# A change to a kernel

A Trainium2 kernel in raw Bass. Each change is traced through the code before it is run; then its result is given, and at the end why.

## The inputs

The reference program's inputs, by name, type and shape:

~~~text
x: float32 [128, 64, 128]
ctx_1024: float32 [128, 64, 128]
mask_BxS2_if0: int32 [128, 64]
mask_1x1xSxS2_if1: int32 [1, 1, 64, 64]
L0_attn_Wq: float32 [128, 128]
L0_attn_bq: float32 [128]
L0_attn_Wk: float32 [128, 128]
L0_attn_bk: float32 [128]
L0_attn_Wv: float32 [128, 128]
L0_attn_bv: float32 [128]
L0_attn_dist_emb: float32 [255, 8]
L0_attn_Wo: float32 [128, 128]
L0_attn_bo: float32 [128]
L0_attn_ln_gamma: float32 [128]
L0_attn_ln_beta: float32 [128]
L0_xattn_Wk: float32 [128, 128]
L0_xattn_bk: float32 [128]
L0_xattn_Wv: float32 [128, 128]
L0_xattn_bv: float32 [128]
L0_xattn_Wq: float32 [128, 128]
L0_xattn_bq: float32 [128]
L0_xattn_Woff: float32 [80, 128]
L0_xattn_boff: float32 [80]
L0_xattn_Wo: float32 [128, 128]
L0_xattn_bo: float32 [128]
L0_ffn_w1: float32 [8, 128, 64]
L0_ffn_b1: float32 [8, 64]
L0_ffn_w2: float32 [8, 64, 128]
L0_ffn_b2: float32 [8, 128]
L0_ffn_centroids: float32 [8, 128]
L0_ffn_w_route: float32 [8, 128]
L1_attn_Wq: float32 [256, 128]
L1_attn_Wkv_down: float32 [64, 128]
L1_attn_Wk_up: float32 [256, 64]
L1_attn_Wv_up: float32 [256, 64]
L1_attn_Wo: float32 [128, 256]
L1_xattn_Wq: float32 [128, 128]
L1_xattn_bq: float32 [128]
L1_xattn_Wk: float32 [128, 128]
L1_xattn_bk: float32 [128]
L1_xattn_Wv: float32 [128, 128]
L1_xattn_bv: float32 [128]
L1_xattn_Wo: float32 [128, 128]
L1_xattn_bo: float32 [128]
L1_ffn_gate_W: float32 [128, 8]
L1_ffn_gate_b: float32 [8]
L1_ffn_expert_W: float32 [8, 128, 128]
L1_ffn_expert_b: float32 [8, 128]
~~~

## The kernel

This version passes the check below. Parts that the changes do not touch are left out, as marked.

~~~python
from contextlib import ExitStack
import concourse.bass as bass
from concourse import mybir
F32 = mybir.dt.float32
F16 = mybir.dt.float16
BF16 = mybir.dt.bfloat16
I32 = mybir.dt.int32
ALU = mybir.AluOpType
ACT = mybir.ActivationFunctionType
AX = mybir.AxisListType.X
B, S, D = 128, 64, 128
P = 128
TILES = B * S // P
G = 2
TURNS = TILES // G
H16, D8 = 16, 8
H8, D32 = 8, 32
NK = 5
HP = H16 // 2
NS = HP * NK * 2
LAT = 64
E = 8
WIN = 2 * S - 1
R8 = float(D8) ** -0.5
R32 = float(D32) ** -0.5
NEG = -1e9 * float(D8) ** 0.5
EPS_LN = 1e-5
QT = 4
M_SLOTS = 4
UNITS = 512
SIGNALS = {}
# ... lines 32 to 48 left out
def psum_plan():
    plan = {"M": {}, "S": {}}
    for stage in STAGES:
        for g in range(G):
            for kind, name in STAGE_USES[stage]:
                d = plan[kind]
                n = M_SLOTS if kind == "M" else 2
                before = list(d)[len(d) - n] if len(d) >= n else None
                d[(name, g)] = (len(d) % n, len(d) // n, before)
    return plan
def attention_stages(l):
    return [f"{l}_A", f"{l}_B", f"{l}_C", f"{l}_D", f"{l}_E", f"{l}_F", f"{l}_G"]
STAGES = (attention_stages("a0") + [f"g0_{n}" for n in "ABCDEFGH"] + [f"f0_{n}" for n in "ABCDE"]
          + ["a1_A", "a1_L"] + attention_stages("a1")[1:] + attention_stages("a2") + ["f1_A", "f1_B"])
STAGE_USES = {}
# ... lines 64 to 91 left out
READ_BY = {"a0_scores": "a0_summed", "a1_scores": "a1_shifted", "a2_scores": "a2_where", "a1_lat": "a1_latent",
# ... lines 93 to 100 left out
ONEHOT_BY = "AVAVAAVAVA"
# ... lines 102 to 105 left out
def spread(ap, axis, n):
    u = ap.unsqueeze(axis)
    shape = list(u.shape)
    shape[axis] = n
    return u.broadcast_to(shape)
def decoder_kernel(nc, A, out):
    tok = lambda a: a.rearrange("b s d -> (b s) d").rearrange("(t p) d -> t p d", p=P)
    x_t, ctx_t, out_t = tok(A["x"]), tok(A["ctx"]), tok(out)
    rel = nc.dram_tensor("rel_scores", [B, S, H16, S], F32, kind="Internal").ap()
    rel_t = rel.rearrange("b l h r -> (b l) (h r)").rearrange("(t p) n -> t p n", p=P)
    with ExitStack() as ctx:
        def sb(name, shape, dt=F32, c=ctx):
            return c.enter_context(nc.sbuf_tensor(name, shape, dt))
        def sem(name):
            return ctx.enter_context(nc.semaphore(name))
        psS = ctx.enter_context(nc.psum_tensor("psS", [P, 2, 2 * UNITS], F32))
        psM = ctx.enter_context(nc.psum_tensor("psM", [P, M_SLOTS, UNITS], F32))
        loaded_weights = sem("loaded_weights")
        prepared = sem("prepared")
        x4_loaded = sem("x4_loaded")
        rel_stored = sem("rel_stored")
        tiles_loaded = sem("tiles_loaded")
        out_stored = sem("out_stored")
        sig = {n: sem(n) for n in SIGNALS}
        m_full = [sem(f"m_full{i}") for i in range(M_SLOTS)]
        s_full = [sem(f"s_full{i}") for i in range(2)]
        dve_step = sem("dve_step")
        pool_step = sem("pool_step")
        turn_sems = range(sig[next(iter(SIGNALS))].num, pool_step.num + 1)
        W = {}
        for name, a in A.items():
            if name in ("x", "ctx") or name.startswith("rel_") or name.startswith("bc_"):
                continue
            W[name] = sb("w_" + name, list(a.shape), a.dtype)
        for name, a in A.items():
            if name.startswith("bc_"):
                W[name] = sb("w_" + name, [P, a.shape[-1]])
        c_normT = sb("c_normT", [P, 2 * E])
        lens = sb("lens", [P, TILES])
        lens_inv = sb("lens_inv", [P, TILES])
        lens_pos = sb("lens_pos", [P, TILES])
        mask01 = sb("mask01", [P, S])
        maskneg = sb("maskneg", [P, S])
        mhalf = sb("mhalf", [P, 1])
        n_loads = len(W) + sum(1 for n in W if n.startswith("bc_") and A[n].shape[0] == 2) + 1
        ident = W["ident"]
        with ExitStack() as c0:
            cn = sb("cn", [E, P], c=c0)
            cn2 = sb("cn2", [E, P], c=c0)
            css = sb("css", [E, 4], c=c0)
            lrow = sb("lrow", [P, 2], c=c0)
            maskf = sb("maskf", [P, S], c=c0)
            lsel = sb("lsel", [P, 2, TILES], c=c0)
            m2 = sb("m2", [P, S], I32, c=c0)
            with nc.Block() as block:
                @block.sync
                def _(sp):
                    for name, w in W.items():
                        a = A[name]
                        if name.startswith("bc_"):
                            rows = a.shape[0]
                            for i in range(rows):
                                n = P // rows
                                sp.dma_start(w[i * n:(i + 1) * n, :],
                                             a[i:i + 1, :].broadcast_to([n, a.shape[1]])).then_inc(loaded_weights, 16)
                        else:
                            sp.dma_start(w[:], a).then_inc(loaded_weights, 16)
                    sp.dma_start(m2[S:P, :], A["mask_ss"]).then_inc(loaded_weights, 16)
                @block.vector
                def _(dve):
                    steps = [0]
                    def link(ins):
                        steps[0] += 1
                        ins.then_inc(dve_step, 1)
                        dve.wait_ge(dve_step, steps[0])
                    dve.wait_ge(loaded_weights, 16 * n_loads)
                    link(dve.memset(mhalf[:, :], -0.5))
                    link(dve.tensor_tensor(W["bc_off"][:, :], W["bc_off"][:, :], W["bc_ref"][:, :], ALU.add))
                    link(dve.tensor_copy(m2[0:S, :], W["mask_ss"][:, :]))
                    link(dve.tensor_scalar(mask01[:, :], m2[:, :], 0.0, None, ALU.not_equal))
                    link(dve.tensor_scalar(maskneg[:, :], mask01[:, :], -1.0, -NEG, ALU.add, ALU.mult))
                    link(dve.tensor_scalar(maskf[:, :], W["mask_bs"][:, :], -1.0, 1.0, ALU.mult, ALU.add))
                    link(dve.tensor_reduce(lrow[:, 0:1], maskf[:, :], AX, ALU.add))
                    link(dve.tensor_scalar(lrow[:, 1:2], lrow[:, 0:1], -1.0, None, ALU.add))
                    for p in range(2):
                        dve.tensor_scalar(lsel[:, p, :], W["seq_of_tile"][:, p * TILES:(p + 1) * TILES], lrow[:, 1:2],
                                          None, ALU.mult).then_inc(prepared, 1)
                    link(dve.tensor_tensor(cn2[:, :], W["centroids"][:, :], W["centroids"][:, :], ALU.mult))
                    dve.tensor_reduce(css[:, 0:1], cn2[:, :], AX, ALU.add).then_inc(prepared, 1)
                    dve.wait_ge(m_full[0], 1)
                    link(dve.tensor_copy(lens[:, :], psM[:, 0, 0:TILES]))
                    link(dve.reciprocal(lens_inv[:, :], lens[:, :]))
                    link(dve.tensor_scalar(lens_pos[:, :], lens[:, :], 0.0, None, ALU.max))
                    dve.wait_ge(pool_step, 1)
                    link(dve.tensor_scalar(css[:, 2:3], css[:, 1:2], 1e12, None, ALU.min))
                    dve.tensor_scalar(cn[:, :], W["centroids"][:, :], css[:, 2:3], None, ALU.mult).then_inc(prepared, 1)
                    dve.wait_ge(m_full[1], 1)
                    link(dve.tensor_copy(c_normT[:, 0:E], psM[:, 1, 0:E]))
                    link(dve.tensor_copy(c_normT[:, E:2 * E], W["w_routeT"][:, :]))
                @block.gpsimd
                def _(pool):
                    pool.wait_ge(prepared, 3)
                    pool.wait_ge(dve_step, 1)
                    pool.tensor_tensor(css[:, 1:2], css[:, 0:1], mhalf[0:E, :], ALU.pow).then_inc(pool_step, 1)
                @block.tensor
                def _(pe):
                    pe.wait_ge(prepared, 2)
                    pe.wait_ge(loaded_weights, 16 * n_loads)
                    for p in range(2):
                        mm = pe.matmul(psM[S * p:S * p + S, 0, 0:TILES], W["ones64"][:, :], lsel[:, p, :],
                                       start=True, stop=True)
                    mm.then_inc(m_full[0], 1)
                    pe.wait_ge(prepared, 4)
                    pe.transpose(psM[:, 1, 0:E], cn[:, :], ident[0:E, 0:E]).then_inc(m_full[1], 1)
            nc.all_engine_barrier(sems_to_clear=turn_sems)
        with ExitStack() as c1:
            q_all = sb("q_all", [P, B * S], c=c1)
            k_all = sb("k_all", [P, B * S], c=c1)
            e_fwd = sb("e_fwd", [P, H16, WIN], c=c1)
            e_rev = sb("e_rev", [P, H16, WIN], c=c1)
            with ExitStack() as c2:
                x4 = sb("x4", [P, QT, D], c=c2)
                xT4 = sb("xT4", [P, QT * P], c=c2)
                emb = sb("emb", [P, 2, WIN], c=c2)
                with nc.Block() as block:
                    @block.sync
                    def _(sp):
                        sp.dma_start(emb[:, 0, :], A["rel_fwd"]).then_inc(loaded_weights, 16)
                        sp.dma_start(emb[:, 1, :], A["rel_rev"]).then_inc(loaded_weights, 16)
                    @block.vector
                    def _(dve):
                        dve.wait_ge(loaded_weights, 16 * (n_loads + 2))
                        for h in range(H16):
                            dve.tensor_scalar(e_fwd[:, h, :], emb[:, 0, :], W["head16"][:, h:h + 1], None, ALU.mult)
                            dve.tensor_scalar(e_rev[:, h, :], emb[:, 1, :], W["head16"][:, h:h + 1], None, ALU.mult)
                with nc.Fori(0, TILES // QT) as it:
                    with nc.Block() as block:
                        @block.sync
                        def _(sp):
                            sp.dma_start(x4[:, :, :], x_t[bass.ds(it * QT, QT)].rearrange("g p d -> p g d")).then_inc(
                                x4_loaded, 16)
                        @block.tensor
                        def _(pe):
                            pe.wait_ge(x4_loaded, it * 16 + 16)
                            for g in range(QT):
                                mm = pe.transpose(psM[:, 0, g * P:(g + 1) * P], x4[:, g, :], ident[:, :])
                            mm.then_inc(m_full[0], 1)
                            pe.wait_ge(sig["a0_xT"], 1)
                            pe.matmul(psM[:, 1, :], W["a0_wq"][:, :], xT4[:, :], start=True, stop=True).then_inc(m_full[1], 1)
                            pe.matmul(psM[:, 2, :], W["a0_wk"][:, :], xT4[:, :], start=True, stop=True).then_inc(m_full[2], 1)
                        @block.scalar
                        def _(act):
                            act.wait_ge(m_full[0], 1)
                            act.copy(xT4[:, :], psM[:, 0, :]).then_inc(sig["a0_xT"], 1)
                            act.wait_ge(m_full[1], 1)
                            act.activation(q_all[:, bass.ds(it * UNITS, UNITS)], psM[:, 1, :], ACT.Identity,
                                           bias=W["a0_bq"][:, 0:1])
                        @block.vector
                        def _(dve):
                            dve.wait_ge(m_full[2], 1)
                            dve.tensor_scalar(k_all[:, bass.ds(it * UNITS, UNITS)], psM[:, 2, :], W["a0_bk"][:, 0:1],
                                              None, ALU.add)
                    nc.all_engine_barrier(sems_to_clear=turn_sems)
            with ExitStack() as c2:
                rbuf = [sb(f"rbuf{i}", [P, S, 2, S], c=c2) for i in range(2)]
                q_l = q_all[:, :].rearrange("p (b s) -> p s b", s=S)
                k_r = k_all[:, :].rearrange("p (b s) -> p s b", s=S)
                CH = 4
                NCH = S // CH
                banks = [psM[:, i, :] for i in range(M_SLOTS)] + [psS[:, i // 2, (i % 2) * UNITS:(i % 2 + 1) * UNITS] for i in range(4)]
                k_full, q_full, k_free, q_free = (sig[n] for n in list(SIGNALS)[:4])
                with nc.Fori(0, HP // 2) as it:
                    with nc.Block() as block:
                        @block.tensor
                        def _(pe):
                            for j in range(2):
                                hp = (it * 2 + j) * 2
                                for c in range(NCH):
                                    n = j * NCH + c
                                    if n >= 4:
                                        pe.wait_ge(k_free, n - 3)
                                    for i in range(CH):
                                        r = c * CH + i
                                        mm = pe.matmul(banks[n % 4][:, i * P:(i + 1) * P], k_r[:, r, :],
                                                       e_fwd[:, bass.ds(hp, 2), S - 1 - r:2 * S - 1 - r], start=True, stop=True)
                                    mm.then_inc(k_full, 1)
                                for c in range(NCH):
                                    n = j * NCH + c
                                    if n >= 4:
                                        pe.wait_ge(q_free, n - 3)
                                    for i in range(CH):
                                        l = c * CH + i
                                        mm = pe.matmul(banks[4 + n % 4][:, i * P:(i + 1) * P], q_l[:, l, :],
                                                       e_rev[:, bass.ds(hp, 2), S - 1 - l:2 * S - 1 - l], start=True, stop=True)
                                    mm.then_inc(q_full, 1)
                        @block.scalar
                        def _(act):
                            for j in range(2):
                                for c in range(NCH):
                                    n = j * NCH + c
                                    act.wait_ge(k_full, n + 1)
                                    src = banks[n % 4].rearrange("p (r h l) -> p r h l", h=2, l=S)
                                    for h in range(2):
                                        ins = act.copy(rbuf[j][:, :, h, c * CH:(c + 1) * CH].rearrange("p l r -> p r l"), src[:, :, h, :])
                                    ins.then_inc(k_free, 1)
                        @block.vector
                        def _(dve):
                            for j in range(2):
                                dve.wait_ge(k_free, (j + 1) * NCH)
                                for c in range(NCH):
                                    n = j * NCH + c
                                    dve.wait_ge(q_full, n + 1)
                                    part = rbuf[j][:, c * CH:(c + 1) * CH, :, :].rearrange("p l h r -> p (l h r)")
                                    dve.tensor_tensor(part, banks[4 + n % 4], part, ALU.add).then_inc(q_free, 1)
                        @block.sync
                        def _(sp):
                            for j in range(2):
                                for c in range(NCH // 2):
                                    sp.wait_ge(q_free, j * NCH + 2 * c + 2)
                                    sp.dma_start(
                                        rel[:, 2 * c * CH:2 * (c + 1) * CH, bass.ds((it * 2 + j) * 2, 2), :],
                                        rbuf[j][:, 2 * c * CH:2 * (c + 1) * CH, :, :]).then_inc(rel_stored, 16)
                            sp.wait_ge(rel_stored, (it + 1) * (16 * NCH))
                    nc.all_engine_barrier(sems_to_clear=turn_sems)
        plan = psum_plan()
        def gs(name, shape, dt=F32):
            return [sb(f"{name}{g}", shape, dt) for g in range(G)]
        x_in = gs("x_in", [P, D])
        c_in = gs("c_in", [P, D])
        rel_in = gs("rel_in", [P, H16 * S])
        xT = gs("xT", [P, P])
        cT = gs("cT", [P, P + 1])
# ... lines 338 to 343 left out
        v32 = gs("v32", [P, 2, H8 // 2, 2, D32 + 1])
        probs = gs("probs", [P, H16 * S])
        probsT = gs("probsT", [P, HP, P])
        rmax = gs("rmax", [P, H16])
        att = gs("att", [P, 2 * P])
        attT = gs("attT", [P, 2, P])
# ... lines 350 to 365 left out
        kvc = gs("kvc", [P, 3, UNITS], BF16)
        table = gs("table", [P, 3, 2, UNITS], BF16)
        small = gs("small", [P, 3, NS])
        hT = gs("hT", [P, UNITS])
# ... lines 370 to 374 left out
        def after(eng, name, g, k=None):
            per = SIGNALS[name]
            eng.wait_ge(sig[name], g * per + (per if k is None else k))
        def await_reader(pe, use):
            name, g = use
            who = READ_BY[name]
            if isinstance(who, tuple):
                after(pe, who[0], g, who[1])
            else:
                after(pe, who, g)
        def fullM(eng, name, g):
            s, n, _ = plan["M"][(name, g)]
            eng.wait_ge(m_full[s], n + 1)
            return psM[:, s, :]
        def takeM(pe, name, g):
            s, _, before = plan["M"][(name, g)]
            if before:
                await_reader(pe, before)
            return psM[:, s, :], m_full[s]
        def fullS(eng, name, g):
            s, n, _ = plan["S"][(name, g)]
            eng.wait_ge(s_full[s], n + 1)
            return psS[:, s, :]
        def takeS(pe, name, g):
            s, _, before = plan["S"][(name, g)]
            if before:
                await_reader(pe, before)
            return psS[:, s, :], s_full[s]
        heads_of = {"a0": (H16, D8), "a1": (H8, D32), "a2": (H16, D8)}
        x_of = {"a0": x_in, "g0": x_a, "f0": x_b, "a1": x_a, "a2": x_b, "f1": x_a}
        x_to = {"a0": x_a, "g0": x_b, "f0": x_a, "a1": x_b, "a2": x_a, "f1": x_out}
        x_ready = {"g0": "a0_x", "f0": "g0_x", "a1": "f0_x", "a2": "a1_x", "f1": "a2_x"}
        wo_of = {"a0": "a0_wo", "g0": "g0_wo", "a1": "a1_wo", "a2": "a2_wo"}
        with nc.Block() as block:
            @block.vector
            def _(dve):
                for g in range(G):
                    dve.memset(v16[g][:], 0.0).then_inc(dve_step, 1)
                    dve.memset(v32[g][:], 0.0).then_inc(dve_step, 1)
                    dve.wait_ge(dve_step, 2 * g + 2)
                    for p in range(2):
                        r = slice(S * p, S * p + S)
                        dve.memset(v16[g][r, :, :, p, D8:D8 + 1], 1.0)
                        dve.memset(v32[g][r, :, :, p, D32:D32 + 1], 1.0)
                    dve.memset(idx[g][:, :, 80:81], 1.0)
                    dve.memset(cT[g][:, P:P + 1], 0.0)
            @block.gpsimd
            def _(pool):
                for g in range(G):
                    pool.memset(table[g][:], 0.0)
            @block.sync
            def _(sp):
                for g in range(G):
                    for dst, src in ((x_in, x_t), (c_in, ctx_t), (rel_in, rel_t)):
                        sp.dma_start(dst[g][:, :], src[g]).then_inc(tiles_loaded, 16)
        nc.all_engine_barrier(sems_to_clear=turn_sems)
        with nc.Fori(0, TURNS) as it:
            with nc.Block() as block:
                @block.sync
                def _(sp):
                    for g in range(G):
                        after(sp, "a0_x", g)
                        nt = ((it + 1) % TURNS) * G + g
                        for dst, src in ((x_in, x_t), (c_in, ctx_t), (rel_in, rel_t)):
                            sp.dma_start(dst[g][:, :], src[bass.ds(nt, 1)].rearrange("o p d -> (o p) d")).then_inc(tiles_loaded, 16)
                    for g in range(G):
                        after(sp, "out_x", g)
                        sp.dma_start(out_t[bass.ds(it * G + g, 1)].rearrange("o p d -> (o p) d"), x_out[g][:, :]).then_inc(
                            out_stored, 16)
                @block.tensor
                def _(pe):
                    def transpose_x(l, g):
                        if l in x_ready:
                            after(pe, x_ready[l], g)
                        elif g == 0:
                            pe.wait_ge(tiles_loaded, (it + 1) * (16 * 3 * G))
                        ps, full = takeM(pe, f"{l}_xT", g)
                        mm = pe.transpose(ps[:, 0:P], x_of[l][g][:, :], ident[:, :])
                        if l == "a0":
                            mm = pe.transpose(ps[:, P:2 * P], c_in[g][:, :], ident[:, :])
                        mm.then_inc(full, 1)
                    def qkv(l, g):
# ... lines 457 to 460 left out
                        if l == "a1":
                            after(pe, "a1_latent", g)
                            for c in range(2):
                                pe.matmul(ps[:, c * P:(c + 1) * P], W["a1_wq"][:, c * P:(c + 1) * P], xT[g][:, :],
                                          start=True, stop=True)
                                mm = pe.matmul(ps[:, (2 + c) * P:(3 + c) * P], W["a1_wk"][:, c * P:(c + 1) * P],
                                               latT[g][:, :], start=True, stop=True)
                            vin, vw, vk = latT[g], W["a1_wv"], 2 * S
                        else:
                            kin = xT[g][:, :] if l == "a0" else cT[g][:, 0:P]
                            pe.matmul(ps[:, 0:P], W[f"{l}_wq"][:, :], xT[g][:, :], start=True, stop=True)
                            mm = pe.matmul(ps[:, P:2 * P], W[f"{l}_wk"][:, :], kin, start=True, stop=True)
                            vin, vw, vk = (xT if l == "a0" else cT)[g], W[f"{l}_wv"], S
                        mm.then_inc(full, 1)
# ... lines 475 to 480 left out
                    def scores(l, g):
                        after(pe, f"{l}_masked", g)
                        ps, full = takeS(pe, f"{l}_scores", g)
                        for b in range(2):
                            for c in range(2 if l == "a1" else 4):
                                lhs = (qk_sb[g] if l == "a1" else qm[g])[:, c, b * S:(b + 1) * S]
                                rhs = kbd[g][:, c if l == "a1" else 0, b, :, :].rearrange("p h r -> p (h r)")
                                mm = pe.matmul(ps[b * S:(b + 1) * S, c * 256:(c + 1) * 256], lhs, rhs, start=True, stop=True)
                        mm.then_inc(full, 1)
                    def transpose_probs(l, g):
                        after(pe, f"{l}_probs", g)
                        for c in range(1 if l == "a1" else 2):
                            ps, full = takeM(pe, f"{l}_pT{c}", g)
                            for i in range(4):
                                n = 4 * c + i
                                mm = pe.transpose(ps[:, i * P:(i + 1) * P], probs[g][:, n * P:(n + 1) * P], ident[:, :])
                            mm.then_inc(full, 1)
# ... lines 498 to 512 left out
                    def transpose_ctx(l, g):
                        after(pe, f"{l}_ctx", g)
                        ps, full = takeM(pe, f"{l}_cT", g)
                        for c in range(2 if l == "a1" else 1):
                            mm = pe.transpose(ps[:, c * P:(c + 1) * P], att[g][:, c * P:(c + 1) * P], ident[:, :])
                        mm.then_inc(full, 1)
                    def project(l, g):
                        after(pe, f"{l}_ctxT", g)
                        ps, full = takeM(pe, f"{l}_o", g)
                        n = 2 if l == "a1" else 1
                        for c in range(n):
                            mm = pe.matmul(ps[:, 0:D], attT[g][:, c, :], W[wo_of[l]][:, c * D:(c + 1) * D],
                                           start=(c == 0), stop=(c == n - 1))
                        mm.then_inc(full, 1)
                    def latent(g):
                        after(pe, "a1_xT", g)
                        ps, full = takeM(pe, "a1_lat", g)
                        pe.matmul(ps[0:LAT, 0:P], W["a1_wkv"][:, :], xT[g][:, :], start=True, stop=True).then_inc(full, 1)
                    def sample_inputs(g):
                        after(pe, "g0_xT", g)
                        ps, full = takeM(pe, "g0_q", g)
                        pe.matmul(ps[:, 0:P], W["g0_wq"][:, :], xT[g][:, :], start=True, stop=True)
                        pe.matmul(ps[:, P:2 * P], xT[g][:, :], W["g0_wq"][:, :], start=True, stop=True).then_inc(full, 1)
                        ps, full = takeM(pe, "g0_kv", g)
                        dst = ps.rearrange("p (b n e w) -> p b e n w", b=2, n=HP, e=2)
# ... lines 538 to 543 left out
                    def offsets(g):
                        after(pe, "g0_qT", g)
                        ps, full = takeM(pe, "g0_off", g)
                        pe.matmul(ps[:, 0:NS], qk_sb[g][:, 0, :], W["g0_woff"][:, :], start=True, stop=True).then_inc(full, 1)
                    def transpose_idx(g):
                        after(pe, "g0_idx", g)
                        ps, full = takeM(pe, "g0_idxT", g)
                        for c in range(2):
                            mm = pe.transpose(ps[0:81, c * P:(c + 1) * P], idx[g][:, c, :], ident[:, :])
                        mm.then_inc(full, 1)
                    def spread_idx(g):
                        after(pe, "g0_idxT", g)
                        for u in range(10):
                            ps, full = takeM(pe, f"g0_eq{u}", g)
                            for i in range(4):
                                half, n = divmod(4 * u + i, 20)
                                mm = pe.matmul(ps[:, i * P:(i + 1) * P], W["spread"][:, n * P:(n + 1) * P],
                                               idxT[g][:, half, :], start=True, stop=True)
                            mm.then_inc(full, 1)
# ... lines 563 to 577 left out
                    def router(g):
                        after(pe, "f0_xT", g)
                        ps, full = takeM(pe, "f0_lg", g)
                        pe.matmul(ps[:, 0:2 * E], xT[g][:, :], c_normT[:, :], start=True, stop=True).then_inc(full, 1)
                        ps, full = takeM(pe, "f0_h", g)
                        for c in range(4):
                            mm = pe.matmul(ps[:, c * P:(c + 1) * P], W["f0_w1"][:, c * P:(c + 1) * P], xT[g][:, :],
                                           start=True, stop=True)
                        mm.then_inc(full, 1)
                    def transpose_gates(g):
                        after(pe, "f0_gates", g)
                        ps, full = takeM(pe, "f0_gT", g)
                        pe.transpose(ps[0:E, 0:P], small[g][:, 0, 0:E], ident[:, :]).then_inc(full, 1)
                    def spread_gates(g):
                        after(pe, "f0_gatesT", g)
                        ps, full = takeM(pe, "f0_gb", g)
                        for c in range(4):
                            mm = pe.matmul(ps[:, c * P:(c + 1) * P], W["expert_rows"][:, c * P:(c + 1) * P],
                                           latT[g][0:E, :], start=True, stop=True)
                        mm.then_inc(full, 1)
                    def experts_out(g):
                        after(pe, "f0_gated", g)
                        ps, full = takeM(pe, "f0_o", g)
                        for c in range(4):
                            pe.matmul(ps[:, 0:D], hT[g][:, c * P:(c + 1) * P], W["f0_w2"][:, c * D:(c + 1) * D],
                                      start=(c == 0), stop=False)
                        pe.matmul(ps[:, 0:D], latT[g][0:E, :], W["f0_b2"][:, :], start=False, stop=True).then_inc(full, 1)
                    def experts1(g):
                        after(pe, "f1_xT", g)
                        ps, full = takeM(pe, "f1_gs", g)
                        pe.matmul(ps[:, 0:E], xT[g][:, :], W["f1_gw"][:, :], start=True, stop=True).then_inc(full, 1)
                        ps, full = takeS(pe, "f1_y", g)
                        for c in range(2):
                            o = ps[:, c * UNITS:(c + 1) * UNITS]
                            pe.matmul(o, xT[g][:, :], W["f1_w"][:, c * UNITS:(c + 1) * UNITS], start=True, stop=False)
                            mm = pe.matmul(o, W["ones_row"][:, :], W["f1_b"][:, c * UNITS:(c + 1) * UNITS], start=False, stop=True)
                        mm.then_inc(full, 1)
# ... lines 615 to 633 left out
                    def copy_xT(l, g):
                        ps = fullM(act, f"{l}_xT", g)
                        ins = act.copy(xT[g][:, :], ps[:, 0:P])
                        ins.then_inc(sig[f"{l}_xT"], 1)
                        if l == "a0":
                            ins = act.copy(cT[g][:, 0:P], ps[:, P:2 * P])
                            ins.then_inc(sig["a0_cT"], 1)
                            after(act, "a0_cT", g)
# ... lines 642 to 651 left out
                    def exponential(l, g):
                        n = heads_of[l][0] * S
                        after(act, f"{l}_shifted", g)
                        act.activation(probs[g][:, 0:n], probs[g][:, 0:n], ACT.Exp,
                                       scale=R32 if l == "a1" else R8).then_inc(sig[f"{l}_probs"], 1)
                    def copy_probsT(l, g):
                        ps = fullM(act, f"{l}_pT0", g)
                        act.copy(probsT[g][:, 0:4, :].rearrange("p n q -> p (n q)"), ps).then_inc(sig[f"{l}_probsT0"], 1)
                    def copy_ctxT(l, g):
                        ps = fullM(act, f"{l}_cT", g)
                        n = 2 if l == "a1" else 1
                        act.copy(attT[g][:, 0:n, :].rearrange("p c q -> p (c q)"), ps[:, 0:n * P]).then_inc(sig[f"{l}_ctxT"], 1)
                    def latent(g):
                        ps = fullM(act, "a1_lat", g)
                        act.copy(latT[g][:, :], ps[0:LAT, 0:P]).then_inc(sig["a1_latent"], 1)
                    def high_parts(g):
                        after(act, "g0_kv", g)
                        act.copy(kvc[g][:, 0, :], kv[g][:, :]).then_inc(sig["g0_hi"], 1)
                        after(act, "g0_rest", g)
                        act.copy(kvc[g][:, 1, :], kv[g][:, :]).then_inc(sig["g0_mid"], 1)
                    def hats(g):
                        after(act, "g0_dist", g)
                        act.activation(dist[g][:, :, :], dist[g][:, :, :], ACT.Abs).then_inc(sig["g0_hat"], 1)
                    def idxT_copy(g):
                        ps = fullM(act, "g0_idxT", g)
                        act.copy(idxT[g][:, :, :].rearrange("p c q -> p (c q)"), ps[0:81, 0:2 * P]).then_inc(sig["g0_idxT"], 1)
                    def onehots(g):
                        for u in range(10):
                            if ONEHOT_BY[u] == "A":
                                ps = fullM(act, f"g0_eq{u}", g)
                                act.activation(onehot[g][:, 4 * u:4 * u + 4, :].rearrange("p n q -> p (n q)"), ps,
                                               ACT.Relu).then_inc(sig["g0_onehotA"], 1)
                    def copy_samples(g):
                        for n in range(HP):
                            ps = fullM(act, f"g0_s{n}", g)
                            act.copy(samp[g][:, n * 10:(n + 1) * 10, :].rearrange("p n w -> p (n w)"), ps[:, 0:NK * 64]).then_inc(
                                sig["g0_sampled"], 1)
                    def sample_exp(g):
                        after(act, "g0_shifted", g)
                        act.activation(small[g][:, 1, :], small[g][:, 1, :], ACT.Exp, scale=0.5 * R8).then_inc(sig["g0_probs"], 1)
                    def logits(g):
                        ps = fullM(act, "f0_lg", g)
                        act.copy(small[g][:, 2, 0:2 * E], ps[:, 0:2 * E]).then_inc(sig["f0_logits"], 1)
                        ps = fullM(act, "f0_h", g)
                        for c in range(4):
                            act.activation(hT[g][:, c * P:(c + 1) * P], ps[:, c * P:(c + 1) * P], ACT.Gelu,
                                           bias=W["f0_b1"][:, c:c + 1]).then_inc(sig["f0_h"], 1)
                    def gate_exp(g):
                        after(act, "f0_shifted", g)
                        act.activation(small[g][:, 1, 0:E], small[g][:, 1, 0:E], ACT.Exp).then_inc(sig["f0_exp"], 1)
                    def gatesT(g):
                        ps = fullM(act, "f0_gT", g)
                        act.copy(latT[g][0:E, :], ps[0:E, 0:P]).then_inc(sig["f0_gatesT"], 1)
                    def gate1_exp(g):
                        after(act, "f1_shifted", g)
                        act.activation(small[g][:, 1, 0:E], small[g][:, 1, 0:E], ACT.Exp).then_inc(sig["f1_exp"], 1)
# ... lines 708 to 729 left out
                def _(dve):
                    steps = [0]
                    def link(ins):
                        steps[0] += 1
                        ins.then_inc(dve_step, 1)
                        dve.wait_ge(dve_step, steps[0])
                    def bc(name, n=D):
                        return W["bc_" + name][:, 0:n]
# ... lines 738 to 773 left out
                    def copy_probsT(l, g):
                        if l != "a1":
                            ps = fullM(dve, f"{l}_pT1", g)
                            dve.tensor_copy(probsT[g][:, 4:8, :], ps.rearrange("p (n q) -> p n q", n=4)).then_inc(
                                sig[f"{l}_probsT1"], 1)
                    def normalise(l, g):
                        heads, d = heads_of[l]
                        ps = fullM(dve, f"{l}_pv", g)
                        o = ps[:, 0:heads * (d + 1)].rearrange("p (h d) -> p h d", h=heads)
                        link(dve.reciprocal(rmax[g][:, 0:heads].unsqueeze(2), o[:, :, d:d + 1]))
                        dve.tensor_tensor(att[g][:, 0:heads * d].rearrange("p (h d) -> p h d", h=heads), o[:, :, 0:d],
                                          spread(rmax[g][:, 0:heads], 2, d), ALU.mult).then_inc(sig[f"{l}_ctx"], 1)
                    def norm(name, g, dst, done):
                        link(dve.bn_stats(stat[g][:, :], hbuf[g][:, :]))
                        dve.bn_aggr(mv[g][:, :], stat[g][:, :]).then_inc(sig[f"{name}_var"], 1)
                        after(dve, f"{name}_rstd", g)
                        return dve.tensor_scalar(dst, hbuf[g][:, :], mv[g][:, 0:1], rstd[g][:, 1:2], ALU.subtract, ALU.mult)
# ... lines 791 to 804 left out
                    def sample_inputs(g):
                        ps = fullM(dve, "g0_q", g)
                        dve.tensor_scalar(qk_sb[g][:, 0, :], ps[:, 0:P], W["g0_bq"][:, 0:1], None, ALU.add).then_inc(sig["g0_qT"], 1)
                        dve.tensor_tensor(q_tok[g][:, :], ps[:, P:2 * P], bc("g0_bq"), ALU.add).then_inc(sig["g0_qtok"], 1)
                        ps = fullM(dve, "g0_kv", g)
                        dve.tensor_tensor(kv[g][:, :].rearrange("p (n w) -> p n w", n=2 * HP), ps.rearrange("p (n w) -> p n w", n=2 * HP),
                                          bc("g0_bkv", UNITS).rearrange("p (n w) -> p n w", n=2 * HP), ALU.add).then_inc(sig["g0_kv"], 1)
                    def split_parts(g):
                        after(dve, "g0_hi", g)
                        dve.tensor_tensor(kv[g][:, :], kv[g][:, :], kvc[g][:, 0, :], ALU.subtract).then_inc(sig["g0_rest"], 1)
                        after(dve, "g0_mid", g)
                        link(dve.tensor_tensor(kvc[g][:, 2, :], kv[g][:, :], kvc[g][:, 1, :], ALU.subtract))
                        for p in range(2):
                            r = slice(S * p, S * p + S)
                            for part in range(3):
                                dve.tensor_copy(table[g][r, part, p, :], kvc[g][r, part, :]).then_inc(sig["g0_table"], 1)
                    def positions(g):
                        ps = fullM(dve, "g0_off", g)
                        dve.scalar_tensor_tensor(out=pos[g][:, :], in0=ps[:, 0:NS], scalar=W["query_pos"][:, 0:1],
                                                 in1=bc("off", NS), op0=ALU.add, op1=ALU.add).then_inc(sig["g0_pos"], 1)
                    def onehots(g):
                        for u in range(10):
                            if ONEHOT_BY[u] == "V":
                                ps = fullM(dve, f"g0_eq{u}", g)
                                dve.tensor_scalar(onehot[g][:, 4 * u:4 * u + 4, :].rearrange("p n q -> p (n q)"), ps, 0.0,
                                                  None, ALU.max).then_inc(sig["g0_onehotV"], 1)
                    def hat_weights(g):
                        after(dve, "g0_hat", g)
                        for e in range(2):
                            link(dve.tensor_scalar(hat[g][:, :, e, :], dist[g][:, e, :].rearrange("p (n h) -> p n h", h=2),
                                                   -1.0, 1.0, ALU.mult, ALU.add))
                        hh = hat[g][:, :, :, :].rearrange("p n e h -> p (n e h)")
                        link(dve.tensor_scalar(hh, hh, 0.0, None, ALU.max))
# ... lines 838 to 872 left out
                    def squares(g):
                        link(dve.tensor_tensor(hbuf[g][:, :], x_b[g][:, :], x_b[g][:, :], ALU.mult))
                        dve.tensor_reduce(rstd[g][:, 0:1], hbuf[g][:, :], AX, ALU.add).then_inc(sig["f0_sq"], 1)
# ... lines 876 to 890 left out
                    def gate_hidden(g):
                        ps = fullM(dve, "f0_gb", g)
                        after(dve, "f0_h", g)
                        dve.tensor_tensor(hT[g][:, :], hT[g][:, :], ps, ALU.mult).then_inc(sig["f0_gated"], 1)
                    def mixture(g):
                        ps = fullM(dve, "f1_gs", g)
                        lg = small[g][:, 2, :]
                        dve.tensor_tensor(lg[:, 0:E], ps[:, 0:E], bc("f1_gb", E), ALU.add).then_inc(sig["f1_scored"], 1)
                        after(dve, "f1_scored", g)
                        link(dve.tensor_scalar(lg[:, 0:E], lg[:, 0:E], 1e-4, None, ALU.max))
                        link(dve.tensor_reduce(lg[:, 8:9], lg[:, 0:E], AX, ALU.max))
                        dve.tensor_scalar(small[g][:, 1, 0:E], lg[:, 0:E], lg[:, 8:9], None, ALU.subtract).then_inc(sig["f1_shifted"], 1)
                    def mixture_gates(g):
                        lg = small[g][:, 2, :]
                        after(dve, "f1_exp", g)
                        link(dve.tensor_reduce(lg[:, 9:10], small[g][:, 1, 0:E], AX, ALU.add))
                        link(dve.reciprocal(lg[:, 10:11], lg[:, 9:10]))
                        dve.tensor_scalar(lg[:, 16:24], small[g][:, 1, 0:E], lg[:, 10:11], None, ALU.mult).then_inc(sig["f1_p"], 1)
# ... lines 909 to 930 left out
                    for stage in STAGES:
# ... lines 932 to 936 left out
                        if stage == "f1_B":
                            dve.wait_ge(out_stored, it * (16 * G))
                            for f in (mixture, mixture_gates, mixture_out):
                                for g in range(G):
# ... lines 941 to 949 left out
                def _(pool):
                    steps = [0]
                    def link(ins):
                        steps[0] += 1
                        ins.then_inc(pool_step, 1)
                        pool.wait_ge(pool_step, steps[0])
                    def masks(l, g):
                        after(pool, f"{l}_qk", g)
# ... lines 958 to 966 left out
                    def bias_residual(l, g):
                        if l in x_ready:
                            after(pool, x_ready[l], g)
                        pool.tensor_tensor(xb[g][:, :], x_of[l][g][:, :], W[f"bc_{l}_bo"][:, :], ALU.add).then_inc(sig[f"{l}_xb"], 1)
                    def rsqrt(name, g, eps):
                        after(pool, f"{name}_var", g)
                        link(pool.tensor_scalar(rstd[g][:, 0:1], mv[g][:, 1:2], eps, None, ALU.add))
                        pool.tensor_tensor(rstd[g][:, 1:2], rstd[g][:, 0:1], mhalf[:, :], ALU.pow).then_inc(sig[f"{name}_rstd"], 1)
                    def norms(l, g):
                        if l == "a0":
                            rsqrt("a0i", g, 1e-12)
                        rsqrt(l, g, EPS_LN)
                    def sampling_index(g):
                        t = bass.ds(it * G + g, 1)
                        after(pool, "g0_pos", g)
                        w = [pw[g][:, i, :] for i in range(4)]
# ... lines 983 to 1014 left out
                        e3 = pw[g][:, 0, 0:64].rearrange("p (a b) -> p a b", a=E)
                        link(pool.tensor_tensor(d3, other, own, ALU.subtract))
                        link(pool.tensor_scalar(r3, d3, 0.0, None, ALU.is_gt))
                        link(pool.tensor_scalar(e3, d3, 0.0, None, ALU.is_equal))
                        link(pool.tensor_tensor(e3, e3, W["bc_lower"][:, :].rearrange("p (a b) -> p a b", a=E), ALU.mult))
                        pool.tensor_tensor(r3, r3, e3, ALU.add).then_inc(sig["f1_rank"], 1)
                    def norm_of_x(g):
                        after(pool, "f0_sq", g)
                        pool.tensor_tensor(rstd[g][:, 1:2], rstd[g][:, 0:1], mhalf[:, :], ALU.pow).then_inc(sig["f0_rnorm"], 1)
                    pool.wait_ge(tiles_loaded, (it + 1) * (16 * 3 * G))
                    for stage in STAGES:
                        l, s = stage.split("_")
                        for g in range(G):
                            if l in ("a0", "a1", "a2") and s == "B":
                                masks(l, g)
                                if l != "a1":
                                    bias_residual(l, g)
                            elif stage == "g0_B":
                                bias_residual("g0", g)
                            elif stage == "g0_C":
                                sampling_index(g)
                            elif stage == "f0_A":
                                norm_of_x(g)
                            elif (l in ("a0", "a1", "a2") and s == "G") or stage in ("g0_H", "f0_E"):
                                norms(l, g)
                            elif stage == "f1_B":
# ... lines 1041 to 1043 left out
            nc.all_engine_barrier(sems_to_clear=turn_sems)
        nc.sync.wait_ge(out_stored, 16 * TILES)
        nc.sync.wait_ge(tiles_loaded, 16 * 3 * G * (TURNS + 1))
def _layout(i):
    import numpy as np
    f = np.float32
    c = np.ascontiguousarray
    p = np.arange(P)
    a = {"x": i["x"], "ctx": i["ctx_1024"]}
    used = i["L0_attn_dist_emb"][S:S + WIN]
    a["rel_fwd"] = c(np.tile(used.T, (H16, 1)))
    a["rel_rev"] = c(np.tile(used[::-1].T, (H16, 1)))
    def split_heads(w, heads, d):
        return w.reshape(-1, heads // 2, 2, d).transpose(0, 2, 1, 3).reshape(w.shape[0], heads * d)
    def col(v):
        return c(v.reshape(-1, P).T)
    a["a0_wq"], a["a0_wk"] = i["L0_attn_Wq"], i["L0_attn_Wk"]
    a["a0_wv"] = c(split_heads(i["L0_attn_Wv"], H16, D8))
    a["a0_wo"] = i["L0_attn_Wo"]
    a["a0_bq"], a["a0_bk"] = col(i["L0_attn_bq"]), col(i["L0_attn_bk"])
    a["bc_a0_bv"] = c(split_heads(i["L0_attn_bv"][None], H16, D8).reshape(2, S))
    a["bc_a0_bo"] = i["L0_attn_bo"][None]
    a["bc_a0_gamma"], a["bc_a0_beta"] = i["L0_attn_ln_gamma"][None], i["L0_attn_ln_beta"][None]
    a["g0_wq"] = c(i["L0_xattn_Wq"].T)
    a["g0_bq"], a["bc_g0_bq"] = col(i["L0_xattn_bq"]), i["L0_xattn_bq"][None]
    wk = split_heads(i["L0_xattn_Wk"].T, H16, D8).reshape(D, 2, HP, 1, D8)
    wv = split_heads(i["L0_xattn_Wv"].T, H16, D8).reshape(D, 2, HP, 1, D8)
    a["g0_wkv"] = c(np.concatenate([wk, wv], 3).reshape(D, 2 * P))
# ... lines 1072 to 1103 left out
    def split_wide(w):
        return w.reshape(w.shape[0], H8 // 2, 2, D32).transpose(0, 2, 1, 3).reshape(w.shape[0], H8 * D32)
# ... lines 1106 to 1129 left out
def kernel(**inputs):
# ... lines 1131 to 1136 left out
    for name, a in _layout({k: _np.asarray(v) for k, v in inputs.items()}).items():
        arrays[f"in_{name}"] = a
        args[name] = nc.dram_tensor(f"in_{name}", a.shape, _mybir.dt.from_np(a.dtype), kind="ExternalInput").ap()
    out = nc.dram_tensor("out_0", (B, S, D), _mybir.dt.float32, kind="ExternalOutput").ap()
# ... lines 1141 to 1144 left out
~~~

## The check

Each version is built for the chip and then run in the instruction-level simulator with its race detector on. The run must end, and the outputs must be finite and agree with the reference within bounds. A version can fail by a data race, a semaphore race, a deadlock, NaN or inf, wrong values, a read of memory that it has not written, or a refusal by the build. The simulator fills memory that was never written with NaN and refuses most reads of bytes that still belong to an earlier tile.

## Change 1, to the kernel above

~~~diff
--- before.py
+++ after.py
@@ -147,7 +147,8 @@
         mask01 = sb("mask01", [P, S])
         maskneg = sb("maskneg", [P, S])
         mhalf = sb("mhalf", [P, 1])
-        n_loads = len(W) + sum(1 for n in W if n.startswith("bc_") and A[n].shape[0] == 2) + 1
+        emb = sb("emb", [P, 2, WIN])
+        n_loads = 2 + len(W) + sum(1 for n in W if n.startswith("bc_") and A[n].shape[0] == 2) + 1
         ident = W["ident"]
         with ExitStack() as c0:
             cn = sb("cn", [E, P], c=c0)
@@ -170,6 +171,8 @@
                                              a[i:i + 1, :].broadcast_to([n, a.shape[1]])).then_inc(loaded_weights, 16)
                         else:
                             sp.dma_start(w[:], a).then_inc(loaded_weights, 16)
+                    sp.dma_start(emb[:, 0, :], A["rel_fwd"]).then_inc(loaded_weights, 16)
+                    sp.dma_start(emb[:, 1, :], A["rel_rev"]).then_inc(loaded_weights, 16)
                     sp.dma_start(m2[S:P, :], A["mask_ss"]).then_inc(loaded_weights, 16)
                 @block.vector
                 def _(dve):
@@ -221,23 +224,9 @@
         with ExitStack() as c1:
             q_all = sb("q_all", [P, B * S], c=c1)
             k_all = sb("k_all", [P, B * S], c=c1)
-            e_fwd = sb("e_fwd", [P, H16, WIN], c=c1)
-            e_rev = sb("e_rev", [P, H16, WIN], c=c1)
             with ExitStack() as c2:
                 x4 = sb("x4", [P, QT, D], c=c2)
                 xT4 = sb("xT4", [P, QT * P], c=c2)
-                emb = sb("emb", [P, 2, WIN], c=c2)
-                with nc.Block() as block:
-                    @block.sync
-                    def _(sp):
-                        sp.dma_start(emb[:, 0, :], A["rel_fwd"]).then_inc(loaded_weights, 16)
-                        sp.dma_start(emb[:, 1, :], A["rel_rev"]).then_inc(loaded_weights, 16)
-                    @block.vector
-                    def _(dve):
-                        dve.wait_ge(loaded_weights, 16 * (n_loads + 2))
-                        for h in range(H16):
-                            dve.tensor_scalar(e_fwd[:, h, :], emb[:, 0, :], W["head16"][:, h:h + 1], None, ALU.mult)
-                            dve.tensor_scalar(e_rev[:, h, :], emb[:, 1, :], W["head16"][:, h:h + 1], None, ALU.mult)
                 with nc.Fori(0, TILES // QT) as it:
                     with nc.Block() as block:
                         @block.sync
@@ -268,18 +257,19 @@
                     nc.all_engine_barrier(sems_to_clear=turn_sems)
             with ExitStack() as c2:
                 rbuf = [sb(f"rbuf{i}", [P, S, 2, S], c=c2) for i in range(2)]
+                epair = sb("epair", [P, 2, 2, 2, WIN], c=c2)
                 q_l = q_all[:, :].rearrange("p (b s) -> p s b", s=S)
                 k_r = k_all[:, :].rearrange("p (b s) -> p s b", s=S)
                 CH = 4
                 NCH = S // CH
                 banks = [psM[:, i, :] for i in range(M_SLOTS)] + [psS[:, i // 2, (i % 2) * UNITS:(i % 2 + 1) * UNITS] for i in range(4)]
-                k_full, q_full, k_free, q_free = (sig[n] for n in list(SIGNALS)[:4])
+                k_full, q_full, k_free, q_free, pair_ready = (sig[n] for n in list(SIGNALS)[:5])
                 with nc.Fori(0, HP // 2) as it:
                     with nc.Block() as block:
                         @block.tensor
                         def _(pe):
                             for j in range(2):
-                                hp = (it * 2 + j) * 2
+                                pe.wait_ge(pair_ready, 4 * (j + 1))
                                 for c in range(NCH):
                                     n = j * NCH + c
                                     if n >= 4:
@@ -287,7 +277,7 @@
                                     for i in range(CH):
                                         r = c * CH + i
                                         mm = pe.matmul(banks[n % 4][:, i * P:(i + 1) * P], k_r[:, r, :],
-                                                       e_fwd[:, bass.ds(hp, 2), S - 1 - r:2 * S - 1 - r], start=True, stop=True)
+                                                       epair[:, j, 0, :, S - 1 - r:2 * S - 1 - r], start=True, stop=True)
                                     mm.then_inc(k_full, 1)
                                 for c in range(NCH):
                                     n = j * NCH + c
@@ -296,10 +286,11 @@
                                     for i in range(CH):
                                         l = c * CH + i
                                         mm = pe.matmul(banks[4 + n % 4][:, i * P:(i + 1) * P], q_l[:, l, :],
-                                                       e_rev[:, bass.ds(hp, 2), S - 1 - l:2 * S - 1 - l], start=True, stop=True)
+                                                       epair[:, j, 1, :, S - 1 - l:2 * S - 1 - l], start=True, stop=True)
                                     mm.then_inc(q_full, 1)
                         @block.scalar
                         def _(act):
+                            act.wait_ge(rel_stored, it * (16 * NCH))
                             for j in range(2):
                                 for c in range(NCH):
                                     n = j * NCH + c
@@ -310,6 +301,12 @@
                                     ins.then_inc(k_free, 1)
                         @block.vector
                         def _(dve):
+                            for j in range(2):
+                                for way in range(2):
+                                    for h in range(2):
+                                        dve.tensor_scalar(epair[:, j, way, h, :], emb[:, way, :],
+                                                          W["head16"][:, bass.ds(it * 4 + (2 * j + h), 1)], None,
+                                                          ALU.mult).then_inc(pair_ready, 1)
                             for j in range(2):
                                 dve.wait_ge(k_free, (j + 1) * NCH)
                                 for c in range(NCH):
@@ -325,7 +322,6 @@
                                     sp.dma_start(
                                         rel[:, 2 * c * CH:2 * (c + 1) * CH, bass.ds((it * 2 + j) * 2, 2), :],
                                         rbuf[j][:, 2 * c * CH:2 * (c + 1) * CH, :, :]).then_inc(rel_stored, 16)
-                            sp.wait_ge(rel_stored, (it + 1) * (16 * NCH))
                     nc.all_engine_barrier(sems_to_clear=turn_sems)
         plan = psum_plan()
         def gs(name, shape, dt=F32):
@@ -424,6 +420,7 @@
                     pool.memset(table[g][:], 0.0)
             @block.sync
             def _(sp):
+                sp.wait_ge(rel_stored, 16 * (S // 8) * HP)
                 for g in range(G):
                     for dst, src in ((x_in, x_t), (c_in, ctx_t), (rel_in, rel_t)):
                         sp.dma_start(dst[g][:, :], src[g]).then_inc(tiles_loaded, 16)
@@ -1021,7 +1018,6 @@
                     def norm_of_x(g):
                         after(pool, "f0_sq", g)
                         pool.tensor_tensor(rstd[g][:, 1:2], rstd[g][:, 0:1], mhalf[:, :], ALU.pow).then_inc(sig["f0_rnorm"], 1)
-                    pool.wait_ge(tiles_loaded, (it + 1) * (16 * 3 * G))
                     for stage in STAGES:
                         l, s = stage.split("_")
                         for g in range(G):
~~~

### Trace

1. The diff, hunk by hunk.
 - `emb` [P, 2, WIN] becomes a permanent SBUF tensor; `n_loads` grows by 2.
 - The two `emb` loads join the first block, on `loaded_weights`.
 - `e_fwd`, `e_rev`, the old `emb` and the block that filled them are removed.
 - `epair` [P, 2, 2, 2, WIN] is allocated after `rbuf`; a fifth signal is named `pair_ready`.
 - PE waits `pair_ready` at `4 * (j + 1)` and takes its moving operand from `epair[:, j, 0 or 1, ...]`.
 - ScalarE gains `act.wait_ge(rel_stored, it * (16 * NCH))`.
 - VectorE writes eight `epair` rows at the start of each trip.
 - SP loses `sp.wait_ge(rel_stored, (it + 1) * (16 * NCH))`.
 - The setup block's SP gains `sp.wait_ge(rel_stored, 16 * (S // 8) * HP)` before the tile loads.
 - Pool loses `pool.wait_ge(tiles_loaded, ...)` in the main loop.

2. Load count. The `W` loop skips names that start with `rel_`, so `rel_fwd` and `rel_rev` are loaded only by the two new lines. Two DMAs at 16 each match the added 2. `dve.wait_ge(loaded_weights, 16 * n_loads)` is therefore the full count, and the barrier after that block orders `emb` before the `epair` writes. The removed wait had the same total, old `n_loads` + 2.

3. `epair` contents. The head column is `it * 4 + (2 * j + h)`. Trip 0 gives 0,1 for j=0 and 2,3 for j=1; trip 2 gives 8,9 and 10,11; trip 3 gives 12,13 and 14,15. The old index `hp = (it*2+j)*2`, two wide, gives the same pairs. `head16` was indexed up to column 15 before, so the range holds. `way` 0 is forward and 1 is reverse, as PE reads them. The window `S-1-r : 2*S-1-r` runs from 63:127 at r=0 to 0:64 at r=63, inside WIN=127. The row scalar is a [P, 1] SBUF operand, a form VectorE takes; its column is held in a register, and the Trainium skill says nothing against that.

4. `pair_ready`. VectorE issues four increments for j=0, then four for j=1. ScalarE and VectorE queues are strict FIFO according to the Trainium skill's PSUM page, so 4 means the first four and 8 means all. The signal is the fifth of `SIGNALS`, inside `turn_sems`, and is cleared by the barrier in each trip. Can trip 1's `epair` write meet trip 0's PE reads? VectorE's last add waits `q_full` at 32, the last matmul of the trip, and the barrier follows as well. That closes it.

5. PSUM within the trip: bank use, `k_free` and `q_free` counts are untouched. The new VectorE instructions touch SBUF only, and VectorE reaches the `k_free` wait after them. ScalarE waits for `k_full`, PE for `pair_ready`, and VectorE's first eight instructions wait for nothing, so no cycle arises.

6. `rbuf` reuse between trips. NCH = 64/4 = 16. Each trip issues 2 × 8 stores, adding 256, which equals `16 * NCH`. ScalarE waits 0, 256, 512, 768 in trips 0 to 3. Could a current-trip store fill part of that count? SP stores only after `q_free`, VectorE adds only after `k_free`, and ScalarE signals `k_free` only after its `rel_stored` wait. Every issued store is therefore included in the full count at that point. The reuse between trips closes.

7. The reader of `rel`. The constant is 16 × 8 × 8 = 1024, and the total is 4 × 256 = 1024. SP waits for all of it before loading `rel_in`. The DRAM read is ordered, and so are the SP loads into `x_in`, `c_in` and `rel_in`, whatever bytes they reuse.

8. Who else writes after trip 3? The last trip's 16 stores read `rbuf[0]` and `rbuf[1]`. SP issues them and goes to the barrier without waiting. No ScalarE trip 4 exists to wait 1024. `nc.all_engine_barrier(sems_to_clear=turn_sems)` joins engines; does it cover DMAs? An issued DMA is complete only when its semaphore has its full increment, by the Trainium skill's DMA page, and `rel_stored` is not in `turn_sems` nor awaited there. The kernel itself carries final waits on `out_stored` and `tiles_loaded` after its last barrier. So the stores may still be reading `rbuf` when the setup block starts.

9. Do the setup block's writes reach `rbuf` bytes? `c1` and `c2` have closed, so `gs` buffers begin where `q_all` began. From that base: `q_all` is 8192 × 4 = 32 KiB, `k_all` 32 KiB, `rbuf[0]` covers 64 to 96 KiB and `rbuf[1]` 96 to 128 KiB. `epair` adds 4064 bytes after.
 The main buffers printed before `table` take, for both g: `x_in`, `c_in`, `xT` 1024 each; `rel_in` 8192; `cT` 1032; `v32` 4224; `probs` and `probsT` 8192 each; `rmax` 128; `att` and `attT` 2048 each; `kvc` 6144. That is 43,272 bytes.

10. Hidden declarations before `table` can be sized from use, not exactly. `onehot` has 40 × 128 elements and feeds a matmul with BF16 `table`; at 2 bytes that is 20,480 for both. `samp` has 80 × 32 elements, 20,480 at fp32, if it too is declared before `table`. `kv` is 4096, `qm` 4096, `kbd` about 8 KiB, `qk_sb` about 4 KiB, five [P, D] pairs (`x_a`, `x_b`, `x_out`, `hbuf`, `xb`) 5 KiB, plus `q_tok`, `idxT`, `pw`, `idx`, `dist`, `hat`, `v16` and `latT`. The sum places `table` roughly 115 to 125 KiB from the base, and its 12,288 bytes fall at least partly in `rbuf[1]`. The exact offset is not formed since lines 338 to 343 and 350 to 365 are left out. `idx`, also written in this block, is probably placed beyond 64 KiB as well.

11. What orders those writes? `pool.memset(table[g][:], 0.0)` has no wait before it. VectorE's memsets wait only on `dve_step`. The new `rel_stored` wait stands on SP alone, in parallel with them, and the barrier comes only after the block. Thus a Pool memset of `table` and an outstanding store reading `rbuf[1]` have no order. The removed SP wait stood before the earlier barrier and supplied exactly that order.

12. The removed Pool wait. Does Pool now read `x_in` early? `masks("a0", g)` comes first, with `after(pool, "a0_qk", g)`. That signal follows the Q and K matmuls, which follow the `xT` copy, the transpose, and PE's `wait_ge(tiles_loaded, (it + 1) * (16 * 3 * G))`. For g=1 PE has already passed the same full count of 96. `bias_residual` then reads loaded bytes in trip 0, a middle trip and the last. The rest of `masks` is left out, but its first line carries the order.

13. Weighing. Counts, values and the reuse across trips hold. The remaining fault is the last trip's stores, still unawaited when `gs` memory over `rbuf` is memset by Pool, and perhaps by VectorE. It exists on every schedule as a missing order; the uncertain part is the hidden buffer sizes, though the 64 KiB span of `rbuf` makes a miss unlikely. A data race between an SBUF memset and a DMA read is forecast.

Verdict before the run: it fails with a data race (chance of passing: 9 in 100).

### Result

The version failed with a data race.

~~~text
RaceCondition: Single-core race (core 0)
WRITE(table0) without proper synchronization with prior op READ(rbuf1) that updates rel_stored to 928, but this WRITE only waited on rel_stored >= 768. The prior op is SDMA packets on HWDGE queue of SP (qSPDynamicHW) engines 0,1,2,3,4,5,6,7,8,9,10,11,12,13,14,15 (#135 on engine 0).
Prior Instruction I-898 :  SP DMACopy out=[dt.float32@rel_scores_set:R[SP_tmp_896][[65536, 128], [1024, 8], [1, 128]], R64[SP_bcreg1_lo:SP_bcreg1_hi]] in=[dt.float32@rbuf1_set+1024:[[8192, 128], [128, 8], [1, 128]], R64[SP_bcreg1_lo:SP_bcreg1_hi]] queue=qSPDynamicHW mode=Copy oob_is_err=True cce_op=AluOpType.bypass single_packet=False ant_dge_precooked=True  update:S[rel_stored]+=16
Current Instruction I-995 :  PL Memset out=[dt.bfloat16@table0_set:[[3072, 128], [1, 3072]]] mode=Const constant=0 
~~~

## Trying a fix

Steps 8 and 11 found this: `rel_stored` 928 is 768 + 160, the last trip's tenth store, reading `rbuf1`; the `table0` memset inherits only 768. Pool needs the full 1024 first. VectorE's setup memsets have the same gap, so both engines get the wait.

~~~diff
--- before.py
+++ after.py
@@ -405,4 +405,5 @@
             @block.vector
             def _(dve):
+                dve.wait_ge(rel_stored, 16 * (S // 8) * HP)
                 for g in range(G):
                     dve.memset(v16[g][:], 0.0).then_inc(dve_step, 1)
@@ -417,4 +418,5 @@
             @block.gpsimd
             def _(pool):
+                pool.wait_ge(rel_stored, 16 * (S // 8) * HP)
                 for g in range(G):
                     pool.memset(table[g][:], 0.0)
~~~

All three engines that write in the setup block now wait for 1024, the exact total of 4 trips of 256, so no store still reads `rbuf` there, and the barrier carries that order to the main loop. No store is left to come, so the count is reachable and unambiguous, and no space is added. The remaining risk is a fault in the main loop hidden by this one, such as the removed Pool wait on `tiles_loaded`, which the `a0_qk` chain appears to cover. Chance of passing: 92 in 100.

The patched version passed the check.

The run confirms that the named race is gone and no later fault shows in the check; it was not run on a chip. The waits cure the fault. They give up overlap between the last stores and the Pool and VectorE memsets. No run tested the VectorE wait alone, and no message names an overlap there. Waiting for 1024 on SP after the `Fori`, followed by a barrier before the setup block, would also serve.

## Why change 1 failed

The deciding rule is from the Trainium skill's DMA page: only the full semaphore increment shows that a DMA is done. Before the change, `sp.wait_ge(rel_stored, (it + 1) * (16 * NCH))` stood before the barrier, which passed the full count to every engine. The added SP wait in the setup block holds only SP. A chip could store zeros into `rel_scores` from `rbuf1`, likely but not run.

The trace in hindsight. The forecast was right, and by the real cause. Steps 8 and 11 decided it. Step 10 is false at "roughly 115 to 125 KiB from the base". The named store reads bytes 4096 to 8191 of `rbuf1`, 100 to 104 KiB by step 9's layout. `table0` has 6144 bytes, so it must start between 94 and 104 KiB. Step 10 rested on left-out declarations and guessed sizes, as did its placing of `idx`. The message settles that `table0` overlaps `rbuf1`; it does not settle any VectorE overlap. Step 12's closed doubt about the removed Pool wait agrees with the patched version, which passes without that wait.

To carry over. When a DMA completion wait before a barrier is moved onto one engine's later block, list every engine that, after that barrier, writes bytes the DMAs read, or reads or writes bytes they write, and check that each one is behind the full count for the last trip too.
